# A change to a kernel

A Trainium2 kernel in raw Bass. Each change is traced through the code before it is run; then its result is given, and at the end why.

## The inputs

From the reference program:

~~~python
kernel_name = 'mk_decoder_postln_d1_seqx_r4_7f59ad'
~~~

The reference program's inputs, by name, type and shape:

~~~text
x: float32 [1, 2048, 256]
ctx_1024: float32 [1, 1601, 256]
itok_BxS_8_8191: int32 [1, 2048]
itok_BxS2_1_8191: int32 [1, 1601]
mask_BxSxS2_if1: int32 [1, 2048, 1601]
L0_attn_W_in: float32 [1024, 256]
L0_attn_conv_w: float32 [512, 4]
L0_attn_conv_b: float32 [512]
L0_attn_W_x: float32 [48, 512]
L0_attn_W_dt: float32 [512, 16]
L0_attn_dt_bias: float32 [512]
L0_attn_A_log: float32 [512, 16]
L0_attn_D_skip: float32 [512]
L0_attn_W_out: float32 [256, 512]
L0_xattn_W_q: float32 [256, 256]
L0_xattn_W_k: float32 [256, 256]
L0_xattn_W_v: float32 [256, 256]
L0_xattn_W_o: float32 [256, 256]
L0_ffn_wf: float32 [256, 256]
L0_ffn_uf: float32 [256, 256]
L0_ffn_bf: float32 [256]
L0_ffn_wi: float32 [256, 256]
L0_ffn_ui: float32 [256, 256]
L0_ffn_bi: float32 [256]
L0_ffn_wc: float32 [256, 256]
L0_ffn_uc: float32 [256, 256]
L0_ffn_bc: float32 [256]
L0_ffn_wo: float32 [256, 256]
L0_ffn_uo: float32 [256, 256]
L0_ffn_bo: float32 [256]
L0_ffn_in_c: float32 [256]
~~~

## The kernel

This version passes the check below. Parts that the changes do not touch are left out, as marked.

~~~python
import concourse.bass as bass
from concourse import mybir
from contextlib import ExitStack
F32 = mybir.dt.float32
BF16 = mybir.dt.bfloat16
I32 = mybir.dt.int32
ALU = mybir.AluOpType
ACT = mybir.ActivationFunctionType
AX = mybir.AxisListType
P = 128
L = 2048
D = 256
# ... lines 13 to 15 left out
TAPS = 4
S2 = 1601
H = 16
HD = D // H
CH = 512
NC = L // CH
LT = CH // P
DB = DI // P
DK = D // P
KT = (S2 + P - 1) // P
KLAST = S2 - (KT - 1) * P
HG = 4
G = H // HG
# ... lines 29 to 36 left out
MSTEP = 400
MASKED = 2.0 ** 100
def wait_alone(eng, sem, value, passed):
    eng.wait_ge(sem, value)
    eng.sem_inc(passed, 1)
def keys_values(nc, io, keep, inputs, delta, scratch):
    with ExitStack() as ctx:
        sb = lambda n, s, t=F32: ctx.enter_context(nc.sbuf_tensor(n, s, t))
        sem = lambda n: ctx.enter_context(nc.semaphore(n))
        ps = [ctx.enter_context(nc.psum_tensor(f"kv_ps{i}", [P, 512], F32)) for i in range(8)]
        flat = delta[:].rearrange("p d n -> p (d n)")
# ... lines 48 to 57 left out
        loaded, pos_loaded = sem("kv_loaded"), sem("pos_loaded")
        ctx_loaded = [sem(f"context{n}_loaded") for n in range(4)]
        k_done, v_done, k1_done, r_done, k2_done, k3_done = (sem(n) for n in (
            "k_done", "v_done", "k1_done", "krest_done", "k2_done", "k3_done"))
        v_out, v1_set, bias_step, stored = sem("v_out"), sem("v1_set"), sem("bias_step"), sem("kv_stored")
# ... lines 63 to 65 left out
        with nc.Block() as block:
            @block.sync
            def _(sp):
                sp.dma_start(wk[:], io["WkT"].rearrange("(k p) n -> p k n", p=P)).then_inc(loaded, 16)
                sp.dma_start(pos[:], io["kpos"].broadcast_to([H, S2])).then_inc(pos_loaded, 16)
# ... lines 71 to 75 left out
                sp.dma_start(keep["ident"][:], io["ident"]).then_inc(pos_loaded, 16)
# ... lines 77 to 82 left out
                sp.dma_start(scratch["kbd"].rearrange("j h n -> h j n"), kbpart[:]).then_inc(stored, 16)
# ... lines 84 to 86 left out
            def _(pool):
                pool.memset(V1[:, :, :, HD:], 0.0).then_inc(v1_set, 1)
                pool.wait_ge(v1_set, 1)
                pool.memset(V1[:, :, :, HD:HD + 1], 1.0).then_inc(v1_set, 1)
            @block.tensor
            def _(pe):
                pe.wait_ge(loaded, 32)
                for u, (m, n) in enumerate(units):
                    lo, w = cuts[n]
# ... lines 96 to 100 left out
                for t in range(KT):
                    rows = P if t < KT - 1 else KLAST
                    if t < 8:
                        pe.wait_ge(r_done, t + 1)
# ... lines 105 to 110 left out
            def second(act, u):
                m, n = units[u]
                lo, w = cuts[n]
                act.wait_ge(r_done, u + 1)
                act.copy(kpart[:, m, 1, lo:lo + w], krest[:, m, lo:lo + w]).then_inc(k2_done, 1)
            @block.scalar
            def _(act):
                for u, (m, n) in enumerate(units):
                    lo, w = cuts[n]
                    act.wait_ge(k_done, u + 1)
                    act.copy(kpart[:, m, 0, lo:lo + w], ps[u][:, 0:w]).then_inc(k1_done, 1)
# ... lines 122 to 124 left out
                for t in range(KT):
                    rows = P if t < KT - 1 else KLAST
                    act.wait_ge(v_done, t + 1)
                    act.copy(V1[0:rows, t, :, 0:HD],
                             ps[t % 8][0:rows, 0:D].rearrange("p (h e) -> p h e", h=H)).then_inc(v_out, 1)
            @block.vector
            def _(dve):
# ... lines 132 to 134 left out
                dve.tensor_reduce(pmax[:], kb[:], AX.X, ALU.max).then_inc(bias_step, 1)
# ... lines 136 to 145 left out
                for u, (m, n) in enumerate(units):
                    lo, w = cuts[n]
                    dve.wait_ge(k1_done, u + 1)
                    dve.tensor_tensor(krest[:, m, lo:lo + w], ps[u][:, 0:w], kpart[:, m, 0, lo:lo + w],
                                      ALU.subtract).then_inc(r_done, 1)
                for u, (m, n) in enumerate(units):
                    lo, w = cuts[n]
                    dve.wait_ge(k2_done, u + 1)
                    dve.tensor_tensor(kpart[:, m, 2, lo:lo + w], krest[:, m, lo:lo + w],
                                      kpart[:, m, 1, lo:lo + w], ALU.subtract).then_inc(k3_done, 1)
def input_buffers(nc, ctx, duT):
    sb = lambda n, s: ctx.enter_context(nc.sbuf_tensor(n, s, F32))
# ... lines 158 to 163 left out
    buffers["loaded"] = ctx.enter_context(nc.semaphore("in_weights"))
    buffers["x_loaded"] = [ctx.enter_context(nc.semaphore(n)) for n in ("xT_even", "xT_odd")]
# ... lines 166 to 181 left out
def ssm_inputs(nc, io, keep, inputs, ssm, scratch):
    with ExitStack() as ctx:
        sb = lambda n, s, t=F32: ctx.enter_context(nc.sbuf_tensor(n, s, t))
        sem = lambda n: ctx.enter_context(nc.semaphore(n))
        ps = [ctx.enter_context(nc.psum_tensor(f"in_ps{i}", [P, 512], F32)) for i in range(8)]
# ... lines 187 to 192 left out
        gate = keep["y"][:, 2 * DB:4 * DB, :].rearrange("p (a d) n -> p a d n", a=2)
# ... lines 194 to 198 left out
        st = [sem("u_gate_stored_even"), sem("u_gate_stored_odd")]
# ... lines 200 to 202 left out
        s = {n: sem(n) for n in names}
        delta, duT, bc, A = ssm["delta"], ssm["duT"], ssm["bc"], ssm["A"]
        NU = 2 * DB
        halves = (slice(0, DB // 2), slice(DB // 2, DB))
        def tok(c):
            return slice(c * CH, (c + 1) * CH)
        with nc.Block() as block:
            @block.sync
            def _(sp):
# ... lines 212 to 215 left out
                for c in range(NC):
# ... lines 217 to 219 left out
                    sp.dma_start(scratch["ud"][c], u[:, c % 2]).then_inc(st[c % 2], 16)
                    sp.wait_ge(s["inproj_out"], NU * (c + 1))
                    sp.dma_start(scratch["gd"][c], gate[:, c % 2]).then_inc(st[c % 2], 16)
# ... lines 223 to 225 left out
            def _(pe):
                ring = [0]
                def bank():
# ... lines 229 to 232 left out
                    return ps[6 + r % 2]
                def inproj(c, half):
                    pe.wait_ge(xl[c % 2], 16 * (c // 2 + 1))
                    for m in range(half * DB, (half + 1) * DB):
# ... lines 237 to 239 left out
                        for k in range(DK):
                            mm = pe.matmul(ps[j % 4][:], w_in[:, k, m * P:(m + 1) * P], xT[:, c % 2, k, :],
                                           start=(k == 0), stop=(k == DK - 1))
                        mm.then_inc(s["inproj_done"], 1)
                def transpose_du(c):
                    pe.wait_ge(s["du_done"], 2 * (c + 1))
                    for t in range(LT):
                        b = bank()
                        for d in range(DB):
                            mm = pe.transpose(b[:, d * P:(d + 1) * P], du[:, d, t * P:(t + 1) * P], keep["ident"][:])
# ... lines 250 to 253 left out
                for c in range(NC):
# ... lines 255 to 259 left out
                    for k in range(DB):
                        mm = pe.matmul(ps[4][0:R + 2 * NS, :], w_x[:, k, :], u[:, c % 2, k, :],
# ... lines 262 to 267 left out
                    for t in range(LT):
                        mm = pe.transpose(ps[5][:, t * n:(t + 1) * n], xdbc[:, t * P:(t + 1) * P],
                                          keep["ident"][0:n, 0:n])
# ... lines 271 to 281 left out
            def _(act):
                ring = [0]
                def bank():
# ... lines 285 to 287 left out
                    return ps[6 + r % 2]
                def proj_out(c):
                    for m in range(DB):
# ... lines 291 to 295 left out
                        act.copy(proj[:, c % 2, m, HALO:], ps[j % 4][:]).then_inc(s["inproj_out"], 1)
                def gate_out(c):
                    for m in range(DB):
# ... lines 299 to 302 left out
                        act.activation(gate[:, c % 2, m, :], ps[j % 4][:], ACT.Silu).then_inc(s["inproj_out"], 1)
# ... lines 304 to 311 left out
                for c in range(NC):
# ... lines 313 to 323 left out
                    act.copy(xdbc[:], ps[4][0:R + 2 * NS, :]).then_inc(s["xdbc_out"], 1)
# ... lines 325 to 352 left out
            def _(dve):
# ... lines 354 to 356 left out
                def convolve(c):
# ... lines 358 to 360 left out
                    for k in reversed(range(TAPS)):
                        for m in range(DB):
                            step = TAPS * DB * c + DB * (TAPS - 1 - k) + m
                            src = proj[:, c % 2, m, k:k + CH]
                            if k == TAPS - 1:
                                dve.wait_ge(s["inproj_out"], NU * c + m + 1)
                                dve.tensor_scalar(conv[:, m, :], src, cw[:, m, k:k + 1], cb[:, m:m + 1],
                                                  ALU.mult, ALU.add).then_inc(s["conv_step"], 1)
                            else:
                                dve.wait_ge(s["conv_step"], step - DB + 1)
                                dve.scalar_tensor_tensor(conv[:, m, :], src, cw[:, m, k:k + 1], conv[:, m, :],
                                                         ALU.mult, ALU.add).then_inc(s["conv_step"], 1)
                convolve(0)
                for c in range(NC):
# ... lines 375 to 377 left out
                    dve.tensor_copy(bc[:, LT * c:LT * (c + 1), :],
                                    ps[5][:, 0:LT * (R + 2 * NS)].rearrange("p (t n) -> p t n", t=LT)).then_inc(
                        s["bc_out"], 1)
                    for i, half in enumerate(halves):
# ... lines 382 to 384 left out
                        dve.tensor_scalar(onep[:, half], small[:, half], 1.0, None, ALU.add).then_inc(
                            s["one_plus"], 1)
                        dve.wait_ge(s["one_plus"], 2 * c + i + 1)
                        dve.scalar_tensor_tensor(small[:, half], onep[:, half], -1.0, small[:, half], ALU.add,
                                                 ALU.subtract).then_inc(s["lost"], 1)
                    for i, half in enumerate(halves):
# ... lines 391 to 394 left out
                        dve.tensor_tensor(delta[:, half, tok(c)], delta[:, half, tok(c)], onep[:, half],
                                          ALU.add).then_inc(s["delta_step"], 1)
# ... lines 397 to 401 left out
def ssm_scan(nc, io, keep, ssm, early, scratch):
    with ExitStack() as ctx:
        sb = lambda n, s, t=F32: ctx.enter_context(nc.sbuf_tensor(n, s, t))
        sem = lambda n: ctx.enter_context(nc.semaphore(n))
        bps = [ctx.enter_context(nc.psum_tensor(f"b_ps{i}", [P, CH], F32)) for i in range(DB)]
        hps = [ctx.enter_context(nc.psum_tensor(f"h_ps{i}", [P, DI], F32)) for i in range(LT)]
# ... lines 408 to 410 left out
        MH = (S2 + 1) // 2
        MT = 2 * (L // P)
# ... lines 413 to 415 left out
        delta, duT, bc, A, y = ssm["delta"], ssm["duT"], ssm["bc"], ssm["A"], keep["y"]
        passed, bT_set, dA_set, b_in, scan_done, h_in, y_step, y_zero = (sem(n) for n in (
            "units_started", "bT_set", "dA_set", "b_in", "scan_done", "h_in", "y_step", "y_zero"))
        m_ld = [sem("mask_even"), sem("mask_odd")]
        m_st = [sem("masked_stored_even"), sem("masked_stored_odd")]
        m_is, m_add, m_cnt = sem("mask_zeros"), sem("mask_added"), sem("mask_counted")
# ... lines 422 to 428 left out
        with nc.Block() as block:
            def part(t, array):
                lo, hi = t % 2 * MH, min(S2, (t % 2 + 1) * MH)
                return array[t // 2 * P:(t // 2 + 1) * P, lo:hi], hi - lo
            def store(sp, t):
                sp.wait_ge(m_is, t + 1)
                tile, width = part(t, scratch["md"])
                sp.dma_start(tile, mz[:, t % 2, 0:width]).then_inc(m_st[t % 2], 16)
            @block.sync
            def _(sp):
                for t in range(MT):
# ... lines 440 to 445 left out
                    if t == 2:
                        load_early(nc, sp, io, scratch, early)
# ... lines 448 to 451 left out
            def _(pool):
                pool.memset(macc[:], 0.0).then_inc(m_add, 1)
                for t in range(MT):
# ... lines 455 to 463 left out
                    pool.tensor_tensor(macc[:, 0:width], macc[:, 0:width], mz[:, t % 2, 0:width],
                                       ALU.add).then_inc(m_add, 1)
# ... lines 466 to 480 left out
            def _(pe):
                def transpose_b(n, c):
                    first = isinstance(n, int) and n == 0 and c == 0
                    pe.wait_ge(bT_set, after(n, c, 4))
                    for d in range(DB):
                        if not first:
                            pe.wait_ge(scan_done, after(n, c, d - 3))
                        for t in range(LT):
                            mm = pe.transpose(bps[d][:, t * P:(t + 1) * P], bT[:, c % 2, t, d * P:(d + 1) * P],
                                              keep["ident"][:])
                        mm.then_inc(b_in, 1)
                def transpose_h(n, c):
                    first = isinstance(n, int) and n == 0 and c == 0
                    pe.wait_ge(scan_done, after(n, c, 4))
                    for t in range(LT):
                        if not first:
                            pe.wait_ge(y_step, after(n, c, t - 3))
                        for d in range(DB):
                            mm = pe.transpose(hps[t][:, d * P:(d + 1) * P], h[:, c % 2, d, t * P:(t + 1) * P],
                                              keep["ident"][:])
# ... lines 501 to 511 left out
            def _(dve):
                dve.memset(y[:], 0.0).then_inc(y_zero, 1)
                dve.wait_ge(y_zero, 1)
                def add_up(n, c, t):
                    dve.wait_ge(h_in, after(n, c, t + 1))
                    dve.scalar_tensor_tensor(y[:, LT * c + t, :], hps[t][:], bc[:, LT * c + t, bass.ds(n + CN, 1)],
                                             y[:, LT * c + t, :], ALU.mult, ALU.add).then_inc(y_step, 1)
                def scan(n, c, d):
# ... lines 520 to 526 left out
                    dve.tensor_tensor_scan(h[:, c % 2, d, :], dA[:, c % 2, d, :], bps[d][:], start,
                                           ALU.mult, ALU.add).then_inc(scan_done, 1)
# ... lines 529 to 547 left out
                dve.tensor_reduce(keep["zeros"][:], macc[:], AX.X, ALU.add).then_inc(m_cnt, 1)
class Norm:
    def __init__(self, nc, ctx, name):
        sb = lambda n, s: ctx.enter_context(nc.sbuf_tensor(name + n, s, F32))
# ... lines 552 to 554 left out
        self.step = ctx.enter_context(nc.semaphore(name + "_step"))
        self.root = ctx.enter_context(nc.semaphore(name + "_root"))
        self.steps = 2 * LT + 2
    def vector(self, dve, c, r, out, ready, inc):
        base = self.steps * c
        dve.wait_ge(*ready)
        for t in range(LT):
            dve.bn_stats(self.stats[:, t, :], r(t)).then_inc(self.step, 1)
        for t in range(LT):
            dve.wait_ge(self.step, base + t + 1)
            dve.bn_aggr(self.mv[:, t, :], self.stats[:, t, :]).then_inc(self.step, 1)
        dve.wait_ge(self.step, base + 2 * LT)
        dve.tensor_scalar(self.std[:], self.mv[:, :, 1], EPS, None, ALU.add).then_inc(self.step, 1)
        dve.wait_ge(self.root, c + 1)
        dve.reciprocal(self.std[:], self.std[:]).then_inc(self.step, 1)
        dve.wait_ge(self.step, base + 2 * LT + 2)
# ... lines 571 to 573 left out
    def scalar(self, act, c):
        act.wait_ge(self.step, self.steps * c + 2 * LT + 1)
        act.activation(self.std[:], self.std[:], ACT.Sqrt).then_inc(self.root, 1)
def early_buffers(nc, ctx):
    b = {n: ctx.enter_context(nc.sbuf_tensor(n, shape, F32)) for n, shape in (
        ("w_out", [P, DB, D]), ("wq", [P, DK, D]), ("dskip", [P, DB]), ("u", [P, DB, CH]), ("gate", [P, DB, CH]))}
    b["weights_loaded"] = ctx.enter_context(nc.semaphore("out_weights"))
    b["ug_loaded"] = [ctx.enter_context(nc.semaphore(n)) for n in ("ug_even", "ug_odd")]
    return b
def load_early(nc, sp, io, scratch, b):
    wl = b["weights_loaded"]
    sp.dma_start(b["w_out"][:], io["WoutT"].rearrange("(k p) n -> p k n", p=P)).then_inc(wl, 16)
# ... lines 586 to 588 left out
    sp.dma_start(b["u"][:], scratch["ud"][0]).then_inc(b["ug_loaded"][0], 16)
    sp.dma_start(b["gate"][:], scratch["gd"][0]).then_inc(b["ug_loaded"][0], 16)
def load_keys(eng, io, keep, scratch, g):
    Kg, k_ld = keep["Kg"][g], keep["keys_loaded"][g]
    for j, part in enumerate(KPART):
        src = scratch["kd"][part, g * HG * HD:(g + 1) * HG * HD, :]
        eng.dma_start(Kg[j * HD:(j + 1) * HD], src.rearrange("(h e) n -> e h n", h=HG)).then_inc(k_ld, 16)
    eng.dma_start(Kg[ONES0:ROWS_A], scratch["kbd"][:, g * HG:(g + 1) * HG, :]).then_inc(k_ld, 16)
    eng.dma_start(Kg[ROWS_A:ROWS_B], io["ones"]).then_inc(k_ld, 16)
def ssm_output(nc, io, keep, early, scratch):
    with ExitStack() as ctx:
        sb = lambda n, s, t=F32: ctx.enter_context(nc.sbuf_tensor(n, s, t))
        sem = lambda n: ctx.enter_context(nc.semaphore(n))
        ps = [ctx.enter_context(nc.psum_tensor(f"out_ps{i}", [P, 512], F32)) for i in range(8)]
        w_out, wq, dskip, wl, ld = (early[n] for n in ("w_out", "wq", "dskip", "weights_loaded", "ug_loaded"))
        x = sb("x_res", [P, 2, LT, D])
        u = [early["u"], sb("u_odd", [P, DB, CH])]
        gate = [early["gate"], sb("gate_odd", [P, DB, CH])]
        yg = sb("yg", [P, 2, DB, CH])
        r1 = sb("r1", [P, 2, LT, D])
        x1 = sb("x1", [P, 2, LT, D])
# ... lines 610 to 614 left out
        st = [sem("x1q_even"), sem("x1q_odd")]
        norm = Norm(nc, ctx, "n1")
        names = ("yT_done", "skip_done", "yg_done", "proj_done", "r_done", "x1_done", "x1T_in", "x1T_done", "q_in",
                 "q_out", "q1_done", "qrest_done", "q2_done", "q3_done", "flag_in", "flag_set", "ones_set")
        s = {n: sem(n) for n in names}
        y = keep["y"]
        with nc.Block() as block:
            @block.gpsimd
            def _(pool):
                for v in ld:
                    pool.wait_ge(v, 48 * (NC // 2))
                for g in range(2):
                    load_keys(pool, io, keep, scratch, g)
            @block.sync
            def _(sp):
                def load(c):
                    if c >= 2:
                        sp.wait_ge(s["yg_done"], c - 1)
                        sp.wait_ge(s["r_done"], 2 * (c - 1))
                    if c:
                        sp.dma_start(u[c % 2][:], scratch["ud"][c]).then_inc(ld[c % 2], 16)
                        sp.dma_start(gate[c % 2][:], scratch["gd"][c]).then_inc(ld[c % 2], 16)
                    sp.dma_start(x[:, c % 2], io["x"][c * CH:(c + 1) * CH, :].rearrange(
                        "(t p) n -> p t n", p=P)).then_inc(ld[c % 2], 16)
                def store_q(c):
                    sp.wait_ge(s["q3_done"], DK * (c + 1))
                    for m in range(DK):
                        sp.dma_start(scratch["qd"][:, m * P:(m + 1) * P, c * CH:(c + 1) * CH].rearrange(
# ... lines 643 to 645 left out
                for c in range(NC):
# ... lines 647 to 649 left out
                    sp.dma_start(scratch["x1d"][c * CH:(c + 1) * CH, :].rearrange("(t p) n -> p t n", p=P),
# ... lines 651 to 658 left out
            def _(pe):
                def transpose_y(c):
                    for d in range(DB):
                        if c:
                            pe.wait_ge(s["skip_done"], DB * (c - 1) + d + 1)
                        for t in range(LT):
                            mm = pe.transpose(ps[d][:, t * P:(t + 1) * P], y[:, LT * c + t, d * P:(d + 1) * P],
                                              keep["ident"][:])
                        mm.then_inc(s["yT_done"], 1)
                pe.wait_ge(s["ones_set"], 1)
                pe.matmul(ps[7][0:1, 0:1], keep["zeros"][:], ones[:], start=True, stop=True).then_inc(s["flag_in"], 1)
                pe.wait_ge(wl, 48)
                def out_proj(c):
                    pe.wait_ge(s["yg_done"], c + 1)
                    for t in range(LT):
                        if c and t % 2 == 0:
                            pe.wait_ge(s["r_done"], 2 * (c - 1) + t // 2 + 1)
                        for k in range(DB):
                            mm = pe.matmul(ps[4 + t // 2][:, (t % 2) * D:(t % 2 + 1) * D],
                                           yg[:, c % 2, k, t * P:(t + 1) * P], w_out[:, k, :],
                                           start=(k == 0), stop=(k == DB - 1))
                        mm.then_inc(s["proj_done"], 1)
                def q_proj(c):
# ... lines 682 to 686 left out
                    for k in range(DK):
                        for t in range(LT):
                            mm = pe.transpose(ps[6 + k][:, t * P:(t + 1) * P], x1[:, c % 2, t, k * P:(k + 1) * P],
                                              keep["ident"][:])
                        mm.then_inc(s["x1T_in"], 1)
                    pe.wait_ge(s["x1T_done"], DK * (c + 1))
                    for m in range(DK):
                        for k in range(DK):
                            mm = pe.matmul(ps[6 + m][:], wq[:, k, m * P:(m + 1) * P], x1T[:, k, :],
# ... lines 696 to 707 left out
            def _(act):
                def first_part(c):
                    for k in range(DK):
# ... lines 711 to 713 left out
                        act.copy(x1T[:, k, :], ps[6 + k][:]).then_inc(s["x1T_done"], 1)
                    for m in range(DK):
# ... lines 716 to 720 left out
                        act.mul(qs[:, m, :], ps[6 + m][:], float(HD) ** -0.5).then_inc(s["q_out"], 1)
# ... lines 722 to 734 left out
            def _(dve):
                dve.memset(ones[:], 1.0).then_inc(s["ones_set"], 1)
                dve.wait_ge(s["flag_in"], 1)
                dve.tensor_scalar(keep["flag"][:], ps[7][0:1, 0:1], 1.0, None, ALU.min).then_inc(s["flag_set"], 1)
                dve.wait_ge(wl, 48)
                def skip_gate(c):
                    dve.wait_ge(ld[c % 2], 48 * (c // 2 + 1))
                    if c >= 2:
                        dve.wait_ge(s["proj_done"], LT * (c - 1))
                    for d in range(DB):
                        dve.wait_ge(s["yT_done"], DB * c + d + 1)
                        dve.scalar_tensor_tensor(yg[:, c % 2, d, :], u[c % 2][:, d, :], dskip[:, d:d + 1], ps[d][:],
                                                 ALU.mult, ALU.add).then_inc(s["skip_done"], 1)
                    dve.wait_ge(s["skip_done"], DB * (c + 1))
                    dve.tensor_tensor(yg[:, c % 2], yg[:, c % 2], gate[c % 2][:], ALU.mult).then_inc(s["yg_done"], 1)
                def residual(c):
                    if c >= 2:
                        dve.wait_ge(s["x1_done"], LT * (c - 1))
                    for i in range(2):
                        dve.wait_ge(s["proj_done"], LT * c + 2 * (i + 1))
                        dve.tensor_tensor(r1[:, c % 2, 2 * i:2 * i + 2, :],
                                          ps[4 + i][:].rearrange("p (t n) -> p t n", t=2),
                                          x[:, c % 2, 2 * i:2 * i + 2, :], ALU.add).then_inc(s["r_done"], 1)
                def first_norm(c):
# ... lines 759 to 761 left out
                    norm.vector(dve, c, lambda t: r1[:, c % 2, t, :], lambda t: x1[:, c % 2, t, :],
                                (s["r_done"], 2 * (c + 1)), s["x1_done"])
# ... lines 764 to 772 left out
                        dve.tensor_tensor(qpart[:, m, 2, :], qrest[:, m, :], qpart[:, m, 1, :],
                                          ALU.subtract).then_inc(s["q3_done"], 1)
                skip_gate(0)
                residual(0)
                for c in range(NC):
                    if c + 1 < NC:
                        skip_gate(c + 1)
                    first_norm(c)
                    if c:
                        split_q(c - 1)
# ... lines 783 to 789 stand in the diff
        pA = [ctx.enter_context(nc.psum_tensor(f"max_ps{i}", [P, 2, 512], F32)) for i in range(2)]
        pB = [ctx.enter_context(nc.psum_tensor(f"exp_ps{i}", [P, CH], F32)) for i in range(3)]
        pX = ctx.enter_context(nc.psum_tensor("pv_ps", [P, CH], F32))
        Kg, k_ld = keep["Kg"], keep["keys_loaded"]
        Qg = [sb(f"Qg{g}", [ROWS_B, HG, CH], BF16) for g in range(G)]
        PB = 4
        PT = sb("PT", [P, PB, HG, CH])
        NM = HG * LT
        half = sb("half", [P, 2, NM, 2])
# ... lines 799 to 804 left out
        V1 = keep["V1"]
        q_ld = [sem(f"Q{g}_loaded") for g in range(G)]
        m_ld = [sem(f"M{g}_loaded") for g in range(G)]
        names = ("mask_loaded", "q_ones", "a_done", "a_max", "half_step", "mT_done", "mT_read",
                 "m_step", "b_done", "exp_done", "pv_done", "x_out", "neg_loaded",
                 "x_started", "loads_started", "guards_started", "parts_started")
        s = {n: sem(n) for n in names}
        UA = 2 * NM
        UH = UA // 2
        UB = KT * HG
        NB = 3
        TB, TP, TX = 3, PB, 1
        def krows(t):
            return P if t < KT - 1 else KLAST
        with nc.Block() as block:
            def item(qc, g, per):
                return qc * (G * per) + g * per
            @block.sync
            def _(sp):
                def load_q(qc, g):
                    for j, part in enumerate(QPART):
                        src = scratch["qd"][part, g * HG * HD:(g + 1) * HG * HD, bass.ds(qc * CH, CH)]
                        sp.dma_start(Qg[g][j * HD:(j + 1) * HD], src.rearrange("(h e) n -> e h n", h=HG)).then_inc(
                            q_ld[g], 16)
                def load_mask(qc, at):
                    src = scratch["md"][bass.ds(qc * CH, CH), :].rearrange("(t p) n -> p t n", p=P)
# ... lines 831 to 842 left out
                def chunk(qc, last):
# ... lines 844 to 846 left out
                    for g in range(G):
                        if not last and g == 0:
                            sp.wait_ge(s["b_done"], item(qc, g, UB) + 1)
                        if not (last and g == G - 1):
                            load_m(qc + (g + 1) // G, (g + 1) % G)
                        if not last:
                            if g == 0:
                                load_mask(qc + 1, at)
                            wait_alone(sp, s["b_done"], item(qc, g, UB) + UB, s["loads_started"])
                            load_q(qc + 1, g)
# ... lines 857 to 862 stand in the diff
                    pool.wait_ge(q_ld[g], 16 * NPAIR)
                for g in range(2, G):
                    load_keys(pool, io, keep, scratch, g)
                def guard(qc, g):
                    at = item(qc, g, 4)
                    new, all_masked = nmax[:, g % 2, :], allm[:, g % 2, :]
                    wait_alone(pool, s["half_step"], at + 1, s["guards_started"])
                    pool.tensor_scalar(all_masked, new, MASKED / 2, 3e38, ALU.is_gt, ALU.mult).then_inc(
                        s["half_step"], 1)
# ... lines 872 to 874 left out
                    pool.tensor_tensor(new, new, all_masked, ALU.add).then_inc(s["half_step"], 1)
# ... lines 876 to 889 left out
                def items(qc):
                    for g in range(G):
# ... lines 892 to 897 left out
            def _(pe):
                def max_unit(qc, g, a, masked):
# ... lines 900 to 907 left out
                    for j in range(2):
                        lo = MSTEP * (2 * hf + j)
                        out = pA[a % 2][:, j, 0:MW]
                        mm = pe.matmul(out, Qg[g][0:ROWS_A, hh, t * P:(t + 1) * P], Kg[g][0:ROWS_A, hh, lo:lo + MW],
                                       start=True, stop=not masked)
                        if masked:
                            mm = pe.matmul(out, negI[:], MB[:, bass.ds((qc % 2) * LT + t, 1), lo:lo + MW],
                                           start=False, stop=True)
                    mm.then_inc(s["a_done"], 1)
                def max_rows(qc, g, user=None):
# ... lines 918 to 920 left out
                    pe.transpose(pA[0][0:NM, 0, 0:P], nmax[:, g % 2, :], keep["ident"][:]).then_inc(s["mT_done"], 1)
                def exp_unit(qc, g, t, hh, masked):
                    b = t * HG + hh
# ... lines 924 to 926 left out
                    back = NB if i >= NB else {0: 1, 1: 3, 2: 2}[i]
                    pe.wait_ge(s["exp_done"], item(qc, g, UB) + b - back + 1 + TB)
# ... lines 929 to 937 left out
                def values(qc, g, t):
                    pe.wait_ge(s["exp_done"], item(qc, g, UB) + HG * (t + 1) + TB)
                    if t == 0:
                        pe.wait_ge(s["x_out"], item(qc, g, 1) + TX)
                    for hh in range(HG):
                        mm = pe.matmul(pX[2 * HD * hh:2 * HD * (hh + 1), :],
                                       V1[0:krows(t), t, g * HG + hh, :],
# ... lines 945 to 947 left out
                def chunk(qc, last, masked):
                    nc.disable_value_cache = masked
                    for g in range(G):
                        run(qc, g, last, masked)
                    nc.disable_value_cache = False
                def run(qc, g, last, masked):
                    after = [(qc + (g + i) // G, (g + i) % G) for i in (1, 2)]
                    k = 0
                    rows_taken = False
                    until = UA if not last or g < G - 2 else UH if g == G - 2 else 0
                    for t in range(KT):
                        hh = 0
                        for step in "EEMVEMEM":
                            if step == "E":
# ... lines 962 to 966 left out
                            elif step == "M" and k < min(until, (t + 1) * UA // KT):
# ... lines 968 to 972 left out
                            elif step == "V" and t >= 2:
                                values(qc, g, t - 2)
                            elif step == "V" and g > 0:
# ... lines 976 to 979 left out
                    if g == G - 1:
# ... lines 981 to 992 left out
                pe.wait_ge(s["q_ones"], 16 * G)
                zeros = pe.value_load(keep["flag"][0:1, 0:1], min_val=0, max_val=1)
# ... lines 995 to 1008 left out
            def _(act):
                for g in range(G):
                    act.dma_start(Qg[g][ONES0:ROWS_A], io["ones"][:, 0:HG, 0:CH]).then_inc(s["q_ones"], 16)
                act.sem_inc(s["exp_done"], TB)
                def x_from_psum(qc, g):
                    wait_alone(act, s["pv_done"], item(qc, g, KT) + KT + TP, s["x_started"])
                    act.copy(X[:, g, bass.ds(qc * CH, CH)], pX[:]).then_inc(s["x_out"], 1)
                def run(qc, g):
                    for t in range(KT):
                        for hh in range(HG):
                            b = t * HG + hh
# ... lines 1020 to 1026 left out
                    if g == G - 1:
                        x_from_psum(qc, g)
                with act.Fori(0, NC) as qc:
                    for g in range(G):
                        run(qc, g)
            @block.vector
            def _(dve):
                dve.sem_inc(s["x_out"], TX)
                dve.sem_inc(s["pv_done"], TP)
                def maxima(qc, g, lo, hi):
                    for a in range(lo, hi):
# ... lines 1038 to 1042 left out
                def both(qc, g):
# ... lines 1044 to 1046 left out
                    dve.tensor_reduce(nmax[:, g % 2, :], half[:, g % 2], AX.X, ALU.min).then_inc(s["half_step"], 1)
# ... lines 1048 to 1052 left out
                def run(qc, g, last):
                    after = [(qc + (g + i) // G, (g + i) % G) for i in (1, 2)]
                    if last and g == G - 1:
# ... lines 1056 to 1058 left out
                    if last and g == G - 2:
# ... lines 1060 to 1062 left out
                    rows_out(*after[0])
                    maxima(*after[1], 4, UH)
                maxima(0, 0, 0, UA)
                both(0, 0)
                maxima(0, 1, 0, 4)
                rows_out(0, 0)
                maxima(0, 1, 4, UH)
                with dve.Fori(0, NC - 1) as qc:
                    for g in range(G):
# ... lines 1072 to 1084 stand in the diff
        gb = sb("gb", [P, 3, DK])
        bo = sb("bo", [1, D])
# ... lines 1087 to 1093 stand in the diff
        x2T = sb("x2T", [P, DK, CH])
        act_g = {g: sb(f"act_{g}", [P, DK, CH]) for g in gates}
        ig = sb("ig", [P, DK, CH])
        cs = sb("cs", [P, DK, CH])
# ... lines 1098 to 1110 stand in the diff
        NW = 1 + 2 * 4 + 3 + 1
        NG = 3 * DK
        with nc.Block() as block:
            @block.sync
            def _(sp):
                def load(c):
                    if c >= 2:
# ... lines 1118 to 1134 stand in the diff
                    sp.dma_start(w[g][:], io[f"w{g}T"].rearrange("(k p) n -> p k n", p=P)).then_inc(wl, 16)
                    sp.dma_start(uw[g][:], io[f"u{g}T"].rearrange("(k p) n -> p k n", p=P)).then_inc(wl, 16)
                with nc.allow_non_contiguous_dma(reason="256 values once"):
# ... lines 1138 to 1143 stand in the diff
                        load(c + 1)
                    sp.wait_ge(s["res_done"], LT * (c + 1))
                    sp.dma_start(out[c * CH:(c + 1) * CH, :].rearrange("(t p) n -> p t n", p=P),
                                 res[:, c % 2]).then_inc(st[c % 2], 16)
                for v in st:
                    sp.wait_ge(v, 16 * (NC // 2))
            @block.gpsimd
            def _(pool):
                pool.memset(onerow[:], 1.0).then_inc(s["row_set"], 1)
            @block.tensor
            def _(pe):
                def state_bias():
                    pe.wait_ge(wl, 16 * NW)
                    for j, g in enumerate(gates):
                        for m in range(DK):
                            for k in range(DK):
                                mm = pe.matmul(ps[6][:, j * DK + m:j * DK + m + 1], uw[g][:, k, m * P:(m + 1) * P],
# ... lines 1161 to 1171 stand in the diff
                    for t in range(LT):
                        if c and t % 2 == 0:
                            pe.wait_ge(s["r_done"], 2 * (c - 1) + t // 2 + 1)
                        for g in range(G):
                            mm = pe.matmul(ps[2 + t // 2][:, (t % 2) * D:(t % 2 + 1) * D],
                                           on[:, g, t * P:(t + 1) * P], wo[:, g, :], start=(g == 0),
                                           stop=(g == G - 1))
                        mm.then_inc(s["proj_done"], 1)
                def gate_products(c):
                    pe.wait_ge(s["x2_done"], LT * (c + 1))
                    if c:
                        pe.wait_ge(s["h_done"], 2 * c)
                    for k in range(DK):
                        for t in range(LT):
                            mm = pe.transpose(ps[4 + k][:, t * P:(t + 1) * P], x2[:, c % 2, t, k * P:(k + 1) * P],
                                              keep["ident"][:])
                        mm.then_inc(s["x2T_in"], 1)
                    pe.wait_ge(s["x2T_done"], DK * (c + 1))
                    for j, g in enumerate(gates):
                        for m in range(DK):
# ... lines 1192 to 1194 left out
                            elif r == 0:
                                pe.wait_ge(s["gb_set"], 1)
                            for k in range(DK):
                                mm = pe.matmul(ps[6 + r % 2][:], w[g][:, k, m * P:(m + 1) * P], x2T[:, k, :],
                                               start=(k == 0), stop=(k == DK - 1))
                            mm.then_inc(s["gate_in"], 1)
                def h_products(c):
                    for t in range(LT):
                        o = ps[4 + t // 2][:, (t % 2) * D:(t % 2 + 1) * D]
                        for k in range(DK):
                            pe.matmul(o, x2T[:, k, t * P:(t + 1) * P], w["o"][:, k, :], start=(k == 0), stop=False)
                        if t == 0:
                            pe.wait_ge(s["c_done"], c + 1)
                        for k in range(DK):
                            pe.matmul(o, cs[:, k, t * P:(t + 1) * P], uw["o"][:, k, :], start=False, stop=False)
# ... lines 1210 to 1216 stand in the diff
                state_bias()
                for c in range(NC):
                    gate_products(c)
                    if c + 1 < NC:
                        out_proj(c + 1)
                    h_products(c)
                    if c + 2 < NC:
                        sums(c + 2)
            @block.scalar
            def _(act):
                norm2.scalar(act, 0)
                for c in range(NC):
                    for k in range(DK):
# ... lines 1230 to 1232 left out
                        act.copy(x2T[:, k, :], ps[4 + k][:]).then_inc(s["x2T_done"], 1)
# ... lines 1234 to 1236 left out
                    else:
                        act.wait_ge(s["gb_set"], 1)
                    for j, g in enumerate(gates):
                        for m in range(DK):
                            r = NG * c + DK * j + m
                            act.wait_ge(s["gate_in"], r + 1)
                            act.activation(act_g[g][:, m, :], ps[6 + r % 2][:], ACT.Tanh if g == "c" else ACT.Sigmoid,
                                           bias=gb[:, j, m:m + 1]).then_inc(s["gate_done"], 1)
                    if c + 1 < NC:
                        norm2.scalar(act, c + 1)
                    for i in range(2):
                        act.wait_ge(s["h_in"], LT * c + 2 * (i + 1))
                        if c:
                            act.wait_ge(s["res_done"], LT * c)
                        act.activation(hh[:, 2 * i:2 * i + 2, :], ps[4 + i][:].rearrange("p (t n) -> p t n", t=2),
                                       ACT.Tanh).then_inc(s["h_done"], 1)
# ... lines 1253 to 1264 stand in the diff
                        j = G * c + g
                        dve.wait_ge(s["sum_done"], j + 1)
                        dve.tensor_tensor(on[:, g, :], X[:, g, c * CH:(c + 1) * CH], ps[j % 2][:],
                                          ALU.mult).then_inc(s["on_done"], 1)
                def second_norm(c):
                    dve.wait_ge(ld[c % 2], 16 * (c // 2 + 1))
                    if c:
                        dve.wait_ge(s["x2_done"], LT * c)
                    for i in range(2):
                        dve.wait_ge(s["proj_done"], LT * c + 2 * (i + 1))
                        dve.tensor_tensor(r2[:, 2 * i:2 * i + 2, :],
                                          ps[2 + i][:].rearrange("p (t n) -> p t n", t=2),
                                          x1[:, c % 2, 2 * i:2 * i + 2, :], ALU.add).then_inc(s["r_done"], 1)
                    if c >= 2:
                        dve.wait_ge(s["r3_done"], c - 1)
                    norm2.vector(dve, c, lambda t: r2[:, t, :], lambda t: x2[:, c % 2, t, :],
                                 (s["r_done"], 2 * (c + 1)), s["x2_done"])
                def cell(c):
# ... lines 1283 to 1287 left out
                    for m in range(DK):
                        last = dve.scalar_tensor_tensor(cs[:, m, :], act_g["f"][:, m, :], c0[:, m:m + 1], ig[:, m, :],
                                                        ALU.mult, ALU.add)
                    last.then_inc(s["c_done"], 1)
                def third_norm(c):
                    dve.wait_ge(s["h_done"], 2 * (c + 1))
                    dve.tensor_tensor(hh[:], hh[:], x2[:, c % 2], ALU.add).then_inc(s["r3_done"], 1)
# ... lines 1295 to 1302 left out
                dve.wait_ge(s["gb_in"], 1)
                dve.tensor_tensor(gb[:], gb[:], ps[6][:, 0:NG].rearrange("p (j m) -> p j m", j=3),
                                  ALU.add).then_inc(s["gb_set"], 1)
# ... lines 1306 to 1312 left out
def program(nc, io, out):
    scratch = {}
    for name, shape, t in (("kd", [3, D, S2], BF16), ("kbd", [3, H, S2], BF16), ("qd", [3, D, L], BF16),
                           ("md", [L, S2], BF16), ("ud", [NC, P, DB, CH], F32), ("gd", [NC, P, DB, CH], F32),
                           ("x1d", [L, D], F32)):
        scratch[name] = nc.dram_tensor("scratch_" + name, shape, t, kind="Internal").ap()
    with ExitStack() as ctx:
        keep = {
            "ident": ctx.enter_context(nc.sbuf_tensor("ident", [P, P], F32)),
            "V1": ctx.enter_context(nc.sbuf_tensor("V1", [P, KT, H, 2 * HD], F32)),
            "zeros": ctx.enter_context(nc.sbuf_tensor("zeros", [P, 1], F32)),
            "flag": ctx.enter_context(nc.sbuf_tensor("flag", [1, 1], I32)),
        }
        y = ctx.enter_context(nc.sbuf_tensor("y_or_X", [P, L // P, DI], F32))
        X = y[:].rearrange("p t n -> p (t n)").rearrange("p (g n) -> p g n", g=G)
        keep["y"] = y
        early = early_buffers(nc, ctx)
        with ExitStack() as ssm_ctx:
            ssm = {n: ssm_ctx.enter_context(nc.sbuf_tensor(n, shape, F32)) for n, shape in (
                ("delta", [P, DB, L]), ("duT", [P, L // P, DI]), ("bc", [P, L // P, R + 2 * NS]),
                ("A", [P, DB, NS]))}
            with ExitStack() as in_ctx:
                inputs = input_buffers(nc, in_ctx, ssm["duT"])
                keys_values(nc, io, keep, inputs, ssm["delta"], scratch)
                ssm_inputs(nc, io, keep, inputs, ssm, scratch)
            ssm_scan(nc, io, keep, ssm, early, scratch)
        with ExitStack() as key_ctx:
# ... lines 1340 to 1347 stand in the diff
    import concourse.bacc as bacc
    from concourse.bass_utils import run_bass_kernel_spmd as launch
    g = {k: np.asarray(v) for k, v in inputs.items()}
    wo_rows = np.zeros((G, P, D), np.float32)
    woT = g["L0_xattn_W_o"].T
    for h in range(H):
        wo_rows[h // HG, 2 * HD * (h % HG):2 * HD * (h % HG) + HD] = woT[h * HD:(h + 1) * HD]
    sel = np.zeros((P, P), np.float32)
    for h in range(HG):
        sel[2 * HD * h + HD, 2 * HD * h:2 * HD * h + HD] = 1.0
    ratio = 2.0 ** (-8.0 / H)
    arrays = {
# ... lines 1360 to 1364 left out
        "WqT": g["L0_xattn_W_q"].T, "WkT": g["L0_xattn_W_k"].T, "WvT": g["L0_xattn_W_v"].T, "WoP": wo_rows,
        "bo": g["L0_ffn_bo"][None], "in_c": g["L0_ffn_in_c"],
        "ident": np.eye(P, dtype=np.float32), "sel": sel,
        "negI": (-MASKED * np.eye(P, dtype=np.float32)).astype(ml_dtypes.bfloat16),
        "ones": np.ones((3, HG, S2), ml_dtypes.bfloat16),
        "slopes": np.array([[ratio ** i] for i in range(1, H + 1)], np.float32),
# ... lines 1371 to 1378 left out
    io = {k: nc.dram_tensor("in_" + k, v.shape, mybir.dt.from_np(v.dtype), kind="ExternalInput").ap()
          for k, v in arrays.items()}
    out = nc.dram_tensor("out", [L, D], F32, kind="ExternalOutput").ap()
    program(nc, io, out)
    r = launch(nc, [{"in_" + k: v for k, v in arrays.items()}], core_ids=[0])
    return r.results[0]["out"].reshape(1, L, D)
~~~

## The check

Each version is built for the chip and then run in the instruction-level simulator with its race detector on. The run must end, and the outputs must be finite and agree with the reference within bounds. A version can fail by a data race, a semaphore race, a deadlock, NaN or inf, wrong values, a read of memory that it has not written, or a refusal by the build. The simulator fills memory that was never written with NaN and refuses most reads of bytes that still belong to an earlier tile. The race detector takes semaphore waits and drains, with what follows from them, as order. Queue order serves between TensorE's matmuls and transposes, except in the row-tile case below; on another engine it does not order a compute instruction's write after an earlier compute instruction's read, whatever the distance. It also counts as data races, when nothing orders them, two engines on one PSUM bank and 32-partition quadrant, reads included; two matmuls from different row tiles of one tiling mode into one bank and quadrant; and two Pool instructions in which different Q7 cores both read or both write the same 16 partitions, the cores being counted from each operand's start partition. A wait on an engine's compute instruction covers its earlier compute instructions. Most reads of SBUF or PSUM bytes last written under another tensor's name are refused, padding included.

## Change 1, to the kernel above

~~~diff
--- before.py
+++ after.py
@@ -783,7 +783,30 @@
                     if c + 1 < NC:
                         residual(c + 1)
                 split_q(NC - 1)
-def attention(nc, io, keep, scratch, X):
+def tail_buffers(nc, ctx, early):
+    flat = {n: early[n][:].rearrange("p d n -> p (d n)") for n in ("w_out", "u", "gate")}
+    b = {"sel": flat["w_out"][:, 0:P], "wo": flat["u"][:, 0:G * D].rearrange("p (g n) -> p g n", g=G),
+         "den": flat["gate"][0:H, 0:L]}
+    for n in ("out_proj_weights", "sums_gathered", "den_step", "reciprocals_in_place"):
+        b[n] = ctx.enter_context(nc.semaphore(n))
+    return b
+def move_sums(sp, X, b, c, back):
+    tokens = slice(c * CH, (c + 1) * CH)
+    for h in range(HG):
+        row = 2 * HD * h + HD
+        rows = X[row:row + 1, :, tokens]
+        spread = b["den"][G * h:G * (h + 1), tokens]
+        if back:
+            sp.dma_start(rows, spread).then_inc(b["reciprocals_in_place"], 16)
+        else:
+            sp.dma_start(spread, rows).then_inc(b["sums_gathered"], 16)
+def invert(dve, b, lo, hi, step):
+    den = b["den"][:, lo * CH:hi * CH]
+    dve.wait_ge(b["sums_gathered"], 16 * HG * hi)
+    dve.tensor_scalar(den, den, 1.0, None, ALU.add).then_inc(b["den_step"], 1)
+    dve.wait_ge(b["den_step"], step + 1)
+    dve.reciprocal(den, den).then_inc(b["den_step"], 1)
+def attention(nc, io, keep, tail_b, scratch, X):
     with ExitStack() as ctx:
         sb = lambda n, s, t=F32: ctx.enter_context(nc.sbuf_tensor(n, s, t))
         sem = lambda n: ctx.enter_context(nc.semaphore(n))
@@ -857,6 +880,15 @@
                 with sp.Fori(0, NC - 1) as qc:
                     chunk(qc, False)
                 chunk(NC - 1, True)
+                sp.dma_start(tail_b["sel"], io["sel"]).then_inc(tail_b["out_proj_weights"], 16)
+                sp.dma_start(tail_b["wo"], io["WoP"].rearrange("g p n -> p g n")).then_inc(
+                    tail_b["out_proj_weights"], 16)
+                sp.wait_ge(s["x_out"], G * (NC - 1) + TX)
+                for c in range(NC - 1):
+                    move_sums(sp, X, tail_b, c, back=False)
+                sp.wait_ge(tail_b["den_step"], 2)
+                for c in range(NC - 1):
+                    move_sums(sp, X, tail_b, c, back=True)
             @block.gpsimd
             def _(pool):
                 for g in range(2):
@@ -1072,13 +1104,13 @@
                         run(qc, g, False)
                 for g in range(G):
                     run(NC - 1, g, True)
-def tail(nc, io, keep, scratch, X, out):
+                invert(dve, tail_b, 0, NC - 1, 0)
+def tail(nc, io, keep, tail_b, scratch, X, out):
     with ExitStack() as ctx:
         sb = lambda n, s, t=F32: ctx.enter_context(nc.sbuf_tensor(n, s, t))
         sem = lambda n: ctx.enter_context(nc.semaphore(n))
         ps = [ctx.enter_context(nc.psum_tensor(f"t_ps{i}", [P, 512], F32)) for i in range(8)]
-        sel = sb("sel", [P, P])
-        wo = sb("wo", [P, G, D])
+        sel, wo, wl_o, rec_ld = (tail_b[n] for n in ("sel", "wo", "out_proj_weights", "reciprocals_in_place"))
         gates = ("f", "i", "c")
         w = {g: sb(f"ffn_w{g}", [P, DK, D]) for g in (*gates, "o")}
         uw = {g: sb(f"ffn_u{g}", [P, DK, D]) for g in (*gates, "o")}
@@ -1087,7 +1119,6 @@
         onerow = sb("onerow", [1, P])
         c0 = sb("c0", [P, DK])
         x1 = sb("x1r", [P, 2, LT, D])
-        den = sb("den", [P, L * H // P])
         on = sb("on", [P, G, CH])
         r2 = sb("r2", [P, LT, D])
         x2 = sb("x2", [P, 2, LT, D])
@@ -1098,13 +1129,10 @@
         hh = sb("hh", [P, LT, D])
         res = sb("res", [P, 2, LT, D])
         wl = sem("gate_weights")
-        wl_o = sem("out_proj_weights")
-        den_ld = sem("sums_gathered")
-        rec_ld = sem("reciprocals_in_place")
         ld = [sem("x1_even"), sem("x1_odd")]
         st = [sem("out_even"), sem("out_odd")]
         norm2, norm3 = Norm(nc, ctx, "n2"), Norm(nc, ctx, "n3")
-        names = ("row_set", "gb_in", "gb_set", "sum_done", "den_done", "on_done", "proj_done", "r_done", "x2_done",
+        names = ("row_set", "gb_in", "gb_set", "sum_done", "on_done", "proj_done", "r_done", "x2_done",
                  "x2T_in", "x2T_done", "gate_in", "gate_done", "ig_done", "c_done", "h_in", "h_done", "r3_done",
                  "res_done")
         s = {n: sem("t_" + n) for n in names}
@@ -1118,17 +1146,7 @@
                         sp.wait_ge(s["r_done"], 2 * (c - 1))
                     sp.dma_start(x1[:, c % 2], scratch["x1d"][c * CH:(c + 1) * CH, :].rearrange(
                         "(t p) n -> p t n", p=P)).then_inc(ld[c % 2], 16)
-                for h in range(HG):
-                    row = 2 * HD * h + HD
-                    sp.dma_start(den[P // HG * h:P // HG * (h + 1), :], X[row:row + 1, :, :].rearrange(
-                        "o g (b n) -> o (g b) n", n=L * H // P)).then_inc(den_ld, 16)
-                sp.dma_start(sel[:], io["sel"]).then_inc(wl_o, 16)
-                sp.dma_start(wo[:], io["WoP"].rearrange("g p n -> p g n")).then_inc(wl_o, 16)
-                sp.wait_ge(s["den_done"], 2)
-                for h in range(HG):
-                    row = 2 * HD * h + HD
-                    sp.dma_start(X[row:row + 1, :, :].rearrange("o g (b n) -> o (g b) n", n=L * H // P),
-                                 den[P // HG * h:P // HG * (h + 1), :]).then_inc(rec_ld, 16)
+                move_sums(sp, X, tail_b, NC - 1, back=False)
                 load(0)
                 sp.dma_start(bo[:], io["bo"]).then_inc(wl, 16)
                 for g in (*gates, "o"):
@@ -1138,6 +1156,8 @@
                     for j, g in enumerate(gates):
                         sp.dma_start(gb[:, j, :], io[f"b{g}"].rearrange("(k p) -> p k", p=P)).then_inc(wl, 16)
                     sp.dma_start(c0[:], io["in_c"].rearrange("(k p) -> p k", p=P)).then_inc(wl, 16)
+                sp.wait_ge(tail_b["den_step"], 4)
+                move_sums(sp, X, tail_b, NC - 1, back=True)
                 load(1)
                 for c in range(NC):
                     if c >= 1 and c + 1 < NC:
@@ -1161,11 +1181,12 @@
                                                c0[:, k:k + 1], start=(k == 0), stop=(k == DK - 1))
                     mm.then_inc(s["gb_in"], 1)
                 def sums(c):
+                    pe.wait_ge(rec_ld, 16 * HG * (NC - 1 if c < NC - 1 else NC))
                     for g in range(G):
                         j = G * c + g
                         if j >= 2:
                             pe.wait_ge(s["on_done"], j - 1)
-                        pe.matmul(ps[j % 2][:], sel[:], X[:, g, c * CH:(c + 1) * CH], start=True,
+                        pe.matmul(ps[j % 2][:], sel, X[:, g, c * CH:(c + 1) * CH], start=True,
                                   stop=True).then_inc(s["sum_done"], 1)
                 def out_proj(c):
                     pe.wait_ge(s["on_done"], G * (c + 1))
@@ -1210,7 +1231,6 @@
                         pe.matmul(o, onerow[:], bo[:], start=False, stop=True).then_inc(s["h_in"], 1)
                 pe.wait_ge(s["row_set"], 1)
                 pe.wait_ge(wl_o, 32)
-                pe.wait_ge(rec_ld, 16 * HG)
                 sums(0)
                 out_proj(0)
                 sums(1)
@@ -1253,12 +1273,9 @@
                 norm3.scalar(act, NC - 1)
             @block.vector
             def _(dve):
-                dve.wait_ge(den_ld, 16 * HG)
-                dve.tensor_scalar(den[:], den[:], 1.0, None, ALU.add).then_inc(s["den_done"], 1)
-                dve.wait_ge(s["den_done"], 1)
-                dve.reciprocal(den[:], den[:]).then_inc(s["den_done"], 1)
+                invert(dve, tail_b, NC - 1, NC, 2)
                 def divide(c):
-                    dve.wait_ge(rec_ld, 16 * HG)
+                    dve.wait_ge(rec_ld, 16 * HG * (NC - 1 if c < NC - 1 else NC))
                     if c:
                         dve.wait_ge(s["proj_done"], LT * c)
                     for g in range(G):
@@ -1340,8 +1357,9 @@
             keep["Kg"] = [key_ctx.enter_context(nc.sbuf_tensor(f"Kg{g}", [ROWS_B, HG, S2], BF16)) for g in range(G)]
             keep["keys_loaded"] = [key_ctx.enter_context(nc.semaphore(f"K{g}_loaded")) for g in range(G)]
             ssm_output(nc, io, keep, early, scratch)
-            attention(nc, io, keep, scratch, X)
-        tail(nc, io, keep, scratch, X, out)
+            tail_b = tail_buffers(nc, ctx, early)
+            attention(nc, io, keep, tail_b, scratch, X)
+        tail(nc, io, keep, tail_b, scratch, X, out)
 def kernel(**inputs):
     import numpy as np
     import ml_dtypes
~~~

### Trace

1. Hunks in order.
 - `tail_buffers`: views `sel`, `wo`, `den` on `w_out`, `u`, `gate`; four semaphores in the outer context.
 - `move_sums`: four DMAs per chunk between X rows and `den`, raising `sums_gathered` or `reciprocals_in_place` by 16 each.
 - `invert`: add and reciprocal on `den` columns, two steps of `den_step`.
 - attention, SP: loads `sel` and `wo`, gathers chunks 0 to 2, waits `den_step` 2, sends chunks 0 to 2 back.
 - attention, DVE: `invert(dve, tail_b, 0, NC - 1, 0)`.
 - tail: own `sel`, `wo`, `den` and their semaphores removed; SP gathers chunk 3, later sends it back; `sums` and `divide` wait for 192 or 256; DVE runs `invert(dve, tail_b, NC - 1, NC, 2)`.
 - `program`: `tail_b` made after `ssm_output` and passed on.

2. Do the views fit? D = 256, HD = 16, G = 4, NC = 2048/512 = 4. `DI` is left out, but X views y's L//P × DI = 16·DI elements as G × L = 8192, so DI = 512 and DB = 4. `w_out` flat is 4·256 = 1024 columns, and `sel` takes 128. `u` flat is 2048, and `wo` takes 4·256 = 1024. `gate` flat is 2048, and `den` takes 16 partitions by 2048. All three fit.

3. Are the borrowed bytes free and under the right name? `early` lives in the outer `ctx`, so the tensors keep their names and are not released. Their last readers are in `ssm_output`: `w_out` in `out_proj`, `u[0]` and `gate[0]` in `skip_gate(2)`. The loads into them are awaited by `dve.wait_ge(ld[c % 2], 48 * (c // 2 + 1))` and `wl` 48. Attention's block comes after that block, and its loads stand behind long chains of attention waits. `sel` and `wo` are written before use, closed by `pe.wait_ge(wl_o, 32)`, which is the full count of two DMAs.

4. Are the DMA shapes legal? `rows` is [1, 4, 512] and `spread` is [4, 512], both 2048 elements. The old code paired [1, 32, 256] with [32, 256], the same kind of pairing with a leading 1. On the X side dim 0 is one partition and the later dims step within that partition's row; on the `den` side dim 0 steps rows. That keeps the Trainium skill's rule in its SBUF page that partitions come from dim 0 alone. The X rows are 16, 48, 80 and 112.

5. Is X complete for chunks 0 to 2 when gathered? `x_out` starts at TX = 1 from DVE and gains one per group from ACT. Chunks 0 to 2 give 12 copies, so 13 is reached with the twelfth; SP waits `G * (NC - 1) + TX` = 13. PE's first `values` waits on `x_out` 1, so the DVE increment comes before any ACT copy, and 13 has one meaning. ACT may be writing chunk 3, columns 1536 to 2047, while the gathers read columns 0 to 1535; these are disjoint bytes.

6. First inversion. The gathers are 3·4 DMAs × 16 = 192. `invert` waits 16·4·3 = 192, the full number issued so far, and no chunk 3 gather exists until the tail. The add raises `den_step` to 1, the reciprocal waits 1 and raises it to 2. SP waits 2, then issues 12 DMAs back, raising `reciprocals_in_place` towards 192. The write back over X follows gather, DVE and `den_step`, so it is ordered after the reads.

7. Second inversion. Tail SP issues four gathers, taking `sums_gathered` to 256; DVE waits 16·4·4 = 256, a total. `step` 2 gives a wait on 3, then 4. SP waits 4. The columns 1536 to 2047 of `den` do not overlap those that the returning DMAs may still be reading. `tensor_scalar` and `reciprocal` run on 16 partitions in place, exact overlap, all in SBUF.

8. What replaces the old `pe.wait_ge(rec_ld, 16 * HG)`? The old count was four DMAs and their full total, 64. Now one semaphore carries two batches: 12 DMAs from attention (192) and 4 from the tail (64). `sums(0)`, `sums(1)` and `sums(2)` wait for 192, `sums(3)` for 256; `divide` the same. Can 192 be reached without the first 12 being complete?

9. Look for an order between batch one's completion and batch two's issue. In attention SP's last lines issue the 12 DMAs, and no line there waits on `reciprocals_in_place`. In the tail SP issues the chunk 3 gathers, `load(0)` and weights, then `sp.wait_ge(tail_b["den_step"], 4)`, then the four returns. `den_step` 4 comes from DVE after `sums_gathered` 256, and that count depends on gathers alone. DVE's `invert` stands before `divide`, so no `rec_ld` wait precedes it. PE's wait on 192 feeds nothing into this chain. Thus no wait found here orders batch two's issue after batch one's increments: for example 11 complete plus one of the new four gives 176 + 16 = 192.

10. Does the same SP queue save it? The Trainium skill's DMA page states that completion is not FIFO per issuing engine, and that two DMAs in flight on one semaphore can pass a wait for the earlier one before its data lands. So the queue gives no order to these increments.

11. Does the end of attention's block save it? A block end that only brings the engines together does not show that outstanding DMAs have landed. Other DMAs are deliberately carried past a block, as `load_early` raising `weights_loaded` and then `pe.wait_ge(wl, 48)` in `ssm_output`; output stores are awaited by `for v in st: sp.wait_ge(v, 16 * (NC // 2))`. The printed lines do not show the block end draining DMA queues. This is the one unseen thing that could rescue the version.

12. Compare other intermediate waits on DMA semaphores. `ld[c % 2]` at 48 is reused only after `yg_done` and `r_done` show the earlier wait passed; `load_q` waits on `b_done` of the previous chunk. The even/odd pairs hold the same discipline. `reciprocals_in_place` at 192 has no such line, so the wait is ambiguous for PE in `sums(0..2)` and for DVE in `divide(0..2)`.

13. Consequence. Even if the simulated timing lets batch one land long before, the later four increments are unordered with PE's and DVE's waits on 192. Because different increments can meet that wait, it is a semaphore race. A data race on rows 16, 48, 80 and 112 of X may or may not follow from the same hole, but the wait itself is the first defect.

14. Remaining places. `sums(3)` and `divide(3)` wait 256, the total, so they are sound. `den_done` leaves `names` along with its users. Weight count `NW` = 13: bo, eight w/u, three b and c0 are still 13. There is no cycle: SP needs DVE's second inversion, which needs only SP's gathers.

15. Weighing. Shapes, space, names, first-batch order and counts hold. The forecast is a semaphore race on `reciprocals_in_place`, at the waits for 192 against the chunk 3 returns. The remaining doubt is whether the block end drains outstanding DMAs.

Verdict before the run: it fails with a semaphore race (chance of passing: 20 in 100).

### Result

The version failed with a semaphore race.

~~~text
SemaphoreRace: SP (I-29024) increments semaphore 186:reciprocals_in_place from 192 to 208 and is not ordered after PE (I-29051)'s wait for it >= 192, which can be met by SP (I-3168) (incremented it to 16), SP (I-3169) (incremented it to 32), SP (I-3170) (incremented it to 48), SP (I-3171) (incremented it to 64), SP (I-3172) (incremented it to 80), SP (I-3173) (incremented it to 96), SP (I-3174) (incremented it to 112), SP (I-3175) (incremented it to 128), SP (I-3176) (incremented it to 144), SP (I-3177) (incremented it to 160), SP (I-3178) (incremented it to 176), SP (I-3179) (incremented it to 192) and also by SP (I-3169) (incremented it to 32), SP (I-3170) (incremented it to 48), SP (I-3171) (incremented it to 64), SP (I-3172) (incremented it to 80), SP (I-3173) (incremented it to 96), SP (I-3174) (incremented it to 112), SP (I-3175) (incremented it to 128), SP (I-3176) (incremented it
~~~

## Trying a fix

Step 9 found this fault: the increment of `reciprocals_in_place` from 192 to 208 is SP's first chunk 3 return, and PE's wait for 192 is in `sums`. SP must see 192 before those returns, so one wait orders them after every counted increment, for `divide` too.

~~~diff
--- before.py
+++ after.py
@@ -1158,4 +1158,5 @@
                     sp.dma_start(c0[:], io["in_c"].rearrange("(k p) -> p k", p=P)).then_inc(wl, 16)
                 sp.wait_ge(tail_b["den_step"], 4)
+                sp.wait_ge(rec_ld, 16 * HG * (NC - 1))
                 move_sums(sp, X, tail_b, NC - 1, back=True)
                 load(1)
~~~

The first 12 returns give 192 with no help from the last four, so SP's wait is unambiguous and cannot deadlock. Increments 208 to 256 then follow all counted ones. `sums_gathered` is already ordered through `den_step` 2. No space or total changes. The remaining risk is a second fault hidden behind the first, such as an unseen access to X or the borrowed buffers. Chance of passing: 89 in 100.

The patched version passed the check.

The run confirms that SP's wait for 192 closes the reported race, and the check finds no second fault; the patched version was not run on a chip. It cures the fault, and the chunk 3 returns and `load(1)` now also wait for the first batch. "SP must see 192 before those returns" is too strong: a semaphore of their own for the chunk 3 returns, with the chunk 3 waits moved to it, would do.

## Why change 1 failed

An increment that a wait for at least a count did not count is safe when it is ordered after that wait, or after the increments that the wait counted. The last four returns had neither order. The rule for the check is the message's; for the chip it rests on the Trainium skill's DMA page, as in step 10.

Before the change the wait was for the total of its semaphore, so no later increment existed.

The trace in hindsight. The forecast was right, and steps 8 to 10 decided it. Step 11 rested on the unseen end of a block; the message settles that doubt, since it finds no such order. Step 13's data race on rows of X is not reported; in the patched version 192 needs all 12 DMAs of the first batch. The intermediate wait on `sums_gathered` was sound already: SP issues the chunk 3 gathers only after `den_step` 2, which follows DVE's wait.

To carry over. When one DMA semaphore is split into an earlier batch with an intermediate wait and a later batch, look for a line that orders the later batch's issue after that wait or after the earlier batch's completion; issue from one queue does not do so.
